# A change to a kernel

A Trainium2 kernel in raw Bass for eight cores. Each change is traced through the code before it is run; then its result is given, and at the end why.

## The inputs

From the reference program:

~~~python
kernel_name = 'mk_seq_postln_d1_jaxref_1024_7bf56a'
~~~

The reference program's inputs, by name, type and shape, before any split over the cores:

~~~text
L0_attn_h: float32 [8, 4096, 1024]
L0_attn_W_dkv: float32 [1024, 128]
L0_attn_b_dkv: float32 [128]
L0_attn_W_dq: float32 [1024, 128]
L0_attn_b_dq: float32 [128]
L0_attn_W_uk: float32 [128, 768]
L0_attn_b_uk: float32 [768]
L0_attn_W_uv: float32 [128, 1024]
L0_attn_b_uv: float32 [1024]
L0_attn_W_uq: float32 [128, 768]
L0_attn_b_uq: float32 [768]
L0_attn_W_qr: float32 [128, 256]
L0_attn_b_qr: float32 [256]
L0_attn_W_kr: float32 [1024, 256]
L0_attn_b_kr: float32 [256]
L0_attn_W_o: float32 [1024, 1024]
L0_attn_b_o: float32 [1024]
L0_ffn_kernel: float32 [1024, 1024]
L0_ffn_bias: float32 [1024]
L0_ffn_a: float32 [1024, 16]
L0_ffn_b: float32 [16, 1024]
~~~

## The kernel

This version passes the check below. Parts that the changes do not touch are left out, as marked.

~~~python
import numpy as np
import ml_dtypes
import concourse.bass as bass
import concourse.mybir as mybir
from concourse.bass_utils import run_bass_kernel_spmd
from contextlib import ExitStack
F32 = mybir.dt.float32
BF16 = mybir.dt.bfloat16
AF = mybir.ActivationFunctionType
ALU = mybir.AluOpType
AX = mybir.AxisListType
bfdt = ml_dtypes.bfloat16
D = 1024
H = 16
NP = H // 2
RANK = 16
MAGIC = 12582912.0
def _host_layout(inp, S):
    f32 = np.float32
    W_uq = np.asarray(inp["L0_attn_W_uq"], f32)
    W_uk = np.asarray(inp["L0_attn_W_uk"], f32)
    b_uq = np.asarray(inp["L0_attn_b_uq"], f32)
# ... lines 23 to 27 left out
    def cat_nope(W, b):
        Wc = np.zeros((W.shape[0], 128 * NP), f32)
        bc = np.zeros((128, NP), f32)
        for p in range(NP):
            Wc[:, 128 * p + 0:128 * p + 48] = W[:, 96 * p:96 * p + 48]
            Wc[:, 128 * p + 64:128 * p + 112] = W[:, 96 * p + 48:96 * p + 96]
            bc[0:48, p] = b[96 * p:96 * p + 48]
            bc[64:112, p] = b[96 * p + 48:96 * p + 96]
        return Wc, bc
    Wq_cat, bq_cat = cat_nope(W_uq, b_uq)
    Wk_cat, bk_cat = cat_nope(W_uk, b_uk)
    def jm(Wr, br):
        Wj = np.zeros((Wr.shape[0], 256), f32)
        bj = np.zeros((128, 2), f32)
        for h in range(16):
            for j in range(8):
                for blk in range(2):
                    Wj[:, 128 * blk + 16 * j + h] = Wr[:, 16 * h + 8 * blk + j]
                    bj[16 * j + h, blk] = br[16 * h + 8 * blk + j]
        return Wj, bj
# ... lines 48 to 80 left out
SEMS = (
    "ld_small", "ld_buv", "ld_wdkv", "ld_wdq", "ld_wkr", "ld_wk", "ld_wuv", "ld_wq", "ld_tail",
    "ld_ht0", "ld_ht1", "ld_ht2", "ld_ht3", "ld_tabk", "ld_tabq", "st_cq0", "st_cq1", "st_rk",
    "ld_krot", "ld_cq", "st_rqa", "st_rqc",
    "ld_qr0", "ld_qr1", "ld_qr2", "ld_qr3", "ld_qr4", "ld_qr5", "ld_qr6", "ld_qr7",
    "ld_rec", "st_wo", "st_wf", "ld_wj0", "ld_wj1", "st_max", "ld_max",
    "ld_wo0", "ld_wo1", "ld_wo2", "ld_wo3", "ld_wf0", "ld_wf1", "ld_wf2", "ld_wf3", "ld_wfk",
    "ld_x0", "ld_x1", "st_x0", "st_x1", "st_out0", "st_out1",
    "ld_xe0", "ld_xe1", "ld_xe2", "ld_xe3", "st_end",
    "init", "bias_in", "x1b_done", "bias_e",
    "mm_ckv", "mm_cq", "mm_kr", "mm_kn", "mm_v", "s_done", "pv_done", "mm_misc",
    "mm_oe", "tr_e", "mm_ze", "mm_fe",
    "ev_ckv", "ev_cq", "ev_kr", "ev_kn", "exp_done", "ln_act", "x1b_e", "x1t_e", "fin_e", "lnr_e",
    "rope_k", "ev_v", "rope_q", "ev_misc", "den_free", "rec_done", "nrm_done", "ln_dve",
    "wj_free", "wq1", "wqz", "wscl", "add_e", "bn_e", "mv_e", "x1_e", "z_e", "nb_e",
)
def build_program(S):
    NQT = S // 512
    NKC = S // 128
    NSP = S // 512
    NPAIR = NQT * NP
    NG = NPAIR * NKC
    TU = NP * NKC
    LAST = NQT - 1
    nc = bass.Bass("TRN2", target_bir_lowering=False)
    dr = {}
    def din(name, shape, dt=F32):
        dr[name] = nc.dram_tensor(name, list(shape), dt, kind="ExternalInput").ap()
# ... lines 109 to 133 left out
    out_d = nc.dram_tensor("out", [S, D], F32, kind="ExternalOutput").ap()
    def scratch(name, shape, dt):
        return nc.dram_tensor(name, list(shape), dt, kind="Internal").ap()
# ... lines 137 to 143 left out
    sbt = nc.alloc_sbuf_tensor
# ... lines 145 to 150 left out
    X = sbt("X", [128, 2048], F32)
# ... lines 152 to 169 left out
    bdkv_sb = sbt("bdkv_sb", [128, 1], F32)
    bdq_sb = sbt("bdq_sb", [128, 1], F32)
    bqc_sb = sbt("bqc_sb", [128, NP], F32)
    bkc_sb = sbt("bkc_sb", [128, NP], F32)
    bqr_sb = sbt("bqr_sb", [128, 2], F32)
    bkr_sb = sbt("bkr_sb", [128, 2], F32)
    eps_sb = sbt("eps_sb", [128, 1], F32)
    bns = sbt("bns", [128, 12], F32)
    mv = sbt("mv", [128, 2], F32)
    lnv = sbt("lnv", [128, 1], F32)
    rstd = sbt("rstd", [128, 1], F32)
    gmax = sbt("gmax", [128, 9], F32)
    scl = sbt("scl", [128, 3], F32)
    wjs = sbt("wjs", [128, 4 * 32], F32)
    assert nc.sbuf_bytes_remaining >= 0
    PS = nc.alloc_psum_tensor("PS", [128, 4096], F32)
    PSb = PS.ap().bitcast(BF16)
    def bank(b):
        return PS[:, 512 * b:512 * (b + 1)]
    def Xh(n, half):
        return X[:, 1024 * (n % 2) + 512 * half:1024 * (n % 2) + 512 * (half + 1)]
    def Xt(n):
        return X[:, 1024 * (n % 2):1024 * (n % 2 + 1)]
    def osb_pair(qt, p):
        o = 4096 * (qt % 2) + 512 * p
        return osb[:, o:o + 512]
    def osb_tok(qt, sub, c):
        o = 4096 * (qt % 2) + 512 * c + 128 * sub
        return osb[:, o:o + 128]
    def osb_sub(qt, sub):
        o = 4096 * (qt % 2)
        return osb[:, o:o + 4096].rearrange("p (c t) -> p c t", t=512)[
            :, :, 128 * sub:128 * (sub + 1)]
# ... lines 203 to 214 left out
    XE = [KsbF[:, 4096 + 1024 * i:4096 + 1024 * (i + 1)] for i in range(4)]
# ... lines 216 to 220 left out
    def at(tile, t, st):
        events.append((tile * 256 + t, len(events), st))
    for T in range(NQT):
        qt, nx = T - 1, T + 1
        tail, more = T > 0, nx < NQT
        seq = []
# ... lines 227 to 234 left out
        if more:
            for k in range(2):
                seq.append((106, ("qr", nx, k)))
            seq.append((112, ("qp", nx, 0)))
            seq.append((112, ("qp", nx, 1)))
        if tail:
            seq.append((114, ("tr", qt, 3)))
        if more:
            seq.append((112, ("qp", nx, 2)))
        if tail:
            for sub in range(4):
                seq.append((122, ("z", qt, sub)))
                for i in range(8):
                    seq.append((122, ("f", qt, sub, i // 4, i % 4)))
        if more:
            for p in range(3, 7):
                seq.append((32 * p + 34, ("qp", nx, p)))
        when = {}
        t = 0.0
        for lo, st in seq:
            t = max(t, lo)
            when[st] = 2 * int(t / 2 + 0.5)
            at(T, when[st], st)
            t += 2.8
        if more:
            at(T, 70.0, ("ql", nx))
            at(T, when["qr", nx, 1] + 1, ("rope", nx))
        if tail:
            ap_t = []
            for ph, kind in ((1, "o"), (2, "f")):
                for sub in range(4):
                    e = when[kind, qt, sub, 1, 3]
                    at(T, e + 2, ("la", qt, ph, sub))
                    at(T, e + 4, ("ap", qt, ph, sub))
                    ap_t.append(e + 4)
            for i in range(4):
                at(T, when["o", qt, 3, 1, i] + 0.1, ("wf", qt, i))
                at(T, when["f", qt, 3, 1, i] + 0.1, ("wo", qt, i))
            for n in range(8):
                at(T, ap_t[n - 2] + 4 if n >= 2 else 1.0 + n, ("xl", qt, 1 + n // 4, n % 4))
    for j in range(16):
        t = 16 + 7 * j if j < 8 else 96 + 10 * (j - 8)
        at(0, t, ("wj", j))
        at(0, (16 + 7 * (j - 2) if j < 10 else 96 + 10 * (j - 10)) + 2 if j >= 2 else 0.5, ("wl", j))
# ... lines 279 to 282 left out
    bg_at = {}
    misc_no = {}
    n_misc = 0
    for k in range(2):
        misc_no["qr", 0, k] = n_misc
        n_misc += 1
    for p in range(NP):
        misc_no["qp", 0, p] = n_misc
        n_misc += 1
    for tm, _, st in events:
        g = int(tm) // 256 * TU + int((tm % 256) * TU / 256)
        bg_at.setdefault(min(g, NG - 1), []).append(st)
    for g in sorted(bg_at):
        for st in bg_at[g]:
            if st[0] in ("qr", "qp", "tr", "z") or (st[0] in ("o", "f") and st[4] == 3):
                misc_no[st] = n_misc
                n_misc += 1
    def misc_of(st):
        return misc_no[st[:4] + (3,)] if st[0] in ("o", "f") else misc_no[st]
    def ln_no(qt, ph, sub):
        return 8 * qt + 4 * (ph - 1) + sub
    ep_at = {}
    for P in range(NPAIR):
        for k, off in enumerate((1, 2, 3, 4, 5, 5, 5 + max(1, NKC // 6))):
            ep_at.setdefault(min((P + 1) * NKC + off, NG), []).append((P, k))
    with ExitStack() as ctx:
        sem = {n: ctx.enter_context(nc.semaphore(n)) for n in SEMS}
        block = ctx.enter_context(nc.Block())
        ld_ht = [sem["ld_ht%d" % b] for b in range(4)]
        st_cq = (sem["st_cq0"], sem["st_cq1"])
        ld_qr = [sem["ld_qr%d" % p] for p in range(8)]
        ld_wj = (sem["ld_wj0"], sem["ld_wj1"])
        ld_wo = [sem["ld_wo%d" % c] for c in range(4)]
# ... lines 316 to 321 left out
        def _(sp):
# ... lines 323 to 326 left out
            def tables_k(s):
                if s:
                    sp.wait_ge(sem["rope_k"], 5 * s)
                sp.dma_start(out=kcos, in_=dr["cosT"][:, 512 * s:512 * (s + 1)]
                             ).then_inc(sem["ld_tabk"], 16)
                sp.dma_start(out=ksin, in_=dr["sinT"][:, 512 * s:512 * (s + 1)]
                             ).then_inc(sem["ld_tabk"], 16)
            def q_step(st):
                qt, par = st[1], st[1] % 2
                tau = 512 * qt
                if st[0] == "ql":
                    sp.wait_ge(st_cq[par], 16 * (qt // 2 + 1))
                    if qt:
                        sp.wait_ge(sem["mm_misc"], misc_no["qp", qt - 1, 7] + 1)
                        sp.wait_ge(sem["rope_q"], 5 * qt)
                    sp.dma_start(out=cq_sb[:, :], in_=cq_scr[:, tau:tau + 512]
# ... lines 343 to 347 left out
                if st[0] == "rope":
                    sp.wait_ge(sem["ev_misc"], misc_no["qr", qt, 1] + 1)
                    sp.dma_start(out=rotq_scr[128:256, 512 * par:512 * (par + 1)],
                                 in_=qrc[:, :]).then_inc(sem["st_rqc"], 16)
# ... lines 352 to 354 left out
                if st[0] == "qp":
                    p = st[2]
                    sp.wait_ge(sem["st_rqc"], 16 * (qt + 1))
                    sp.wait_ge(sem["st_rqa"], 16 * (qt + 1))
                    sp.wait_ge(sem["ev_misc"], misc_no[st] + 1)
                    for r0, hh in ((48, 2 * p), (112, 2 * p + 1)):
                        src = rotq_scr[:, 512 * par:512 * (par + 1)].rearrange(
# ... lines 362 to 367 left out
            for s in range(NSP):
                tau = 512 * s
                sp.wait_ge(sem["ev_kr"], 2 * s + 2)
                sp.dma_start(out=rotk_scr[128:256, tau:tau + 512], in_=krc
                             ).then_inc(sem["st_rk"], 16)
                sp.wait_ge(sem["ev_cq"], s + 1)
                sp.dma_start(out=cq_scr[:, tau:tau + 512], in_=cqst[s % 2]
                             ).then_inc(st_cq[s % 2], 16)
# ... lines 376 to 382 left out
                sp.wait_ge(sem["st_rk"], 32 * (s + 1))
                sp.wait_ge(sem["ev_kn"], 8 * (s + 1))
                for r0, odd in ((48, 0), (112, 1)):
                    src = rotk_scr[:, tau:tau + 512].rearrange(
# ... lines 387 to 393 left out
            def ep_step(P, k):
                if k == 5:
# ... lines 396 to 398 left out
                    for hh in range(2):
                        for q in range(2):
                            for r in range(2):
# ... lines 402 to 405 left out
                                ).then_inc(sem["ld_rec"], 16)
            def tail_step(st):
                if st[0] == "xl":
                    qt, ph, sub = st[1:]
                    n = ln_no(qt, ph, sub)
                    if n < 2:
                        sp.wait_ge(sem["wqz"], 8)
                    elif (n - 2) % 8 < 4:
                        sp.wait_ge(st_x[n % 2], 16 * (2 * ((n - 2) // 8) + (n - 2) % 4 // 2 + 1))
                        sp.wait_ge(sem["x1b_done"], 4 * ((n - 2) // 8) + (n - 2) % 4 + 1)
                    else:
                        sp.wait_ge(st_out[n % 2], 16 * (2 * ((n - 2) // 8) + (n - 2) % 4 // 2 + 1))
                    if ph == 1:
                        src = dr["h"][512 * qt + 128 * sub:512 * qt + 128 * (sub + 1), :]
                    else:
                        sp.wait_ge(st_x[sub % 2], 16 * (2 * qt + sub // 2 + 1))
                        src = x1_scr[128 * sub:128 * (sub + 1), :]
                    sp.dma_start(out=Xt(n), in_=src).then_inc(ld_x[n % 2], 16)
                if st[0] == "ap":
                    qt, ph, sub = st[1:]
                    n = ln_no(qt, ph, sub)
                    sp.wait_ge(sem["ln_dve"], 4 * n + 4)
                    if ph == 1:
                        sp.dma_start(out=x1_scr[128 * sub:128 * (sub + 1), :], in_=Xt(n)
                                     ).then_inc(st_x[n % 2], 16)
                    else:
                        sp.dma_start(out=out_d[512 * qt + 128 * sub:512 * qt + 128 * (sub + 1), :],
                                     in_=Xt(n)).then_inc(st_out[n % 2], 16)
                if st[0] == "wl":
                    j = st[1]
                    if j >= 10:
                        sp.wait_ge(sem["wqz"], j - 9)
                    elif j >= 2:
                        sp.wait_ge(sem["wj_free"], j - 1)
                    else:
                        sp.wait_ge(sem["mm_kr"], 2 * NSP)
                        sp.wait_ge(sem["mm_cq"], NSP)
                    sp.dma_start(out=Xt(j), in_=dr["W_ffn"][128 * (j % 8):128 * (j % 8 + 1), :]
                                 ).then_inc(ld_wj[j % 2], 16)
                if st[0] == "ws":
                    sp.wait_ge(sem["wscl"], 1)
                    sp.dma_start(out=max_scr[0:1, :], in_=gmax[:, 8:9]).then_inc(sem["st_max"], 16)
                    sp.wait_ge(sem["st_max"], 16)
                    sp.dma_start(out=wjs[:, :], in_=max_scr[0:1, :].partition_broadcast(128)
                                 ).then_inc(sem["ld_max"], 16)
                if st[0] == "wj" and st[1] >= 8:
                    c = st[1] - 8
                    sp.wait_ge(sem["wqz"], c + 1)
                    sp.dma_start(out=wf_p[:, 1024 * c:1024 * (c + 1)], in_=x1b[:, :]
                                 ).then_inc(sem["st_wf"], 16)
# ... lines 456 to 476 left out
            for i in range(4):
                for hf in range(2):
                    sp.wait_ge(sem["fin_e"], 2 * i + hf + 1)
                    sp.dma_start(out=out_d[512 * LAST + 128 * i:512 * LAST + 128 * (i + 1),
                                           512 * hf:512 * (hf + 1)],
# ... lines 482 to 486 left out
        def _(gp):
            gp.dma_start(out=wdkv_sb, in_=dr["W_dkv"].rearrange("(c p) n -> p c n", p=128)
                         ).then_inc(sem["ld_wdkv"], 16)
            def load_h(s):
                b = s % 4
                if s >= 4:
                    gp.wait_ge(sem["mm_cq"], s - 3)
                if s >= 2:
                    gp.wait_ge(ld_ht[(s - 2) % 4], 32 * ((s - 2) // 4 + 1))
                for k in range(2):
                    gp.dma_start(
                        out=hTb[b][:, 2048 * k:2048 * (k + 1)].rearrange("p (c t) -> p c t", t=512),
                        in_=dr["hT"][512 * k:512 * (k + 1), 512 * s:512 * (s + 1)].rearrange(
                            "(c p) t -> p c t", p=128)).then_inc(ld_ht[b], 16)
# ... lines 501 to 504 left out
            gp.dma_start(out=wdq_sb, in_=dr["W_dq"].rearrange("(c p) n -> p c n", p=128)
                         ).then_inc(sem["ld_wdq"], 16)
            gp.dma_start(out=wk_sb, in_=dr["Wk_cat"]).then_inc(sem["ld_wk"], 16)
            gp.dma_start(out=wuv_sb, in_=dr["W_uv"]).then_inc(sem["ld_wuv"], 16)
            gp.dma_start(out=buv_sb, in_=dr["b_uv"].partition_broadcast(128)
                         ).then_inc(sem["ld_buv"], 16)
            load_h(1)
            gp.dma_start(out=wq_sb[:, :], in_=dr["Wq_cat"]).then_inc(sem["ld_wq"], 16)
            gp.dma_start(out=wqr_sb[:, :], in_=dr["Wqr_jm"]).then_inc(sem["ld_wq"], 16)
            gp.memset(eps_sb[:, :], 1e-5).then_inc(sem["init"], 1)
            gp.memset(zb_sb[:, :], 0.0).then_inc(sem["init"], 1)
            gp.memset(ones_sb[:, :], 1.0).then_inc(sem["init"], 1)
            for s in range(2, NSP):
                load_h(s)
            gp.dma_start(out=a_sb[:, :].rearrange("p (c n) -> p c n", n=RANK),
                         in_=dr["a_l"].rearrange("(c p) n -> p c n", p=128)
                         ).then_inc(sem["ld_tail"], 16)
            gp.dma_start(out=bpad_sb[:, :], in_=dr["bpad"]).then_inc(sem["ld_tail"], 16)
            gp.wait_ge(sem["ld_krot"], 32 * NSP)
# ... lines 524 to 533 left out
            def tail_step(st):
                if st[0] == "xl":
                    qt, ph, sub = st[1:]
                    n = ln_no(qt, ph, sub)
                    if n == 0:
                        gp.wait_ge(sem["ld_tail"], 64)
                    gp.wait_ge(ld_x[n % 2], 16 * (n // 2 + 1))
                    gp.tensor_tensor(Xt(n), Xt(n), (bo_sb if ph == 1 else bf_sb)[:, :], op=ALU.add
                                     ).then_inc(sem["bias_in"], 1)
                if st[0] == "ap" and st[2] == 1:
                    qt, ph, sub = st[1:]
                    n = ln_no(qt, ph, sub)
                    gp.wait_ge(sem["ln_dve"], 4 * n + 4)
                    if n == 0:
                        gp.wait_ge(sem["st_wf"], 128)
                    elif sub:
                        gp.wait_ge(sem["mm_misc"], misc_no["tr", qt, sub - 1] + 1)
                    else:
                        gp.wait_ge(sem["mm_misc"], misc_no["tr", qt - 1, 3] + 1)
                    gp.tensor_copy(x1b[:, :], Xt(n)).then_inc(sem["x1b_done"], 1)
                if st[0] == "wo":
                    qt, c = st[1:]
                    if qt < 0:
                        gp.wait_ge(sem["st_wo"], 32)
                        gp.wait_ge(sem["mm_cq"], NSP)
                    else:
                        gp.wait_ge(sem["mm_misc"], misc_no["f", qt, 3, 1, 3] + 1)
                    gp.dma_start(out=wbuf[:, 2048 * c:2048 * (c + 1)],
                                 in_=wo_p[:, 2048 * c:2048 * (c + 1)]).then_inc(ld_wo[c], 16)
                if st[0] == "wf":
                    qt, c = st[1:]
                    gp.wait_ge(sem["st_wf"], 128)
                    gp.wait_ge(sem["mm_misc"], misc_no["o", qt, 3, 1, 3] + 1)
                    gp.dma_start(out=wbuf[:, 2048 * c:2048 * (c + 1)],
                                 in_=wf_p[:, 2048 * c:2048 * (c + 1)]).then_inc(ld_wf[c], 16)
            for g in range(NG):
                for st in bg_at.get(g, ()):
                    tail_step(st)
            gp.wait_ge(sem["pv_done"], NG)
            gp.memset(Vsb[:, 4096:4608], 0.0).then_inc(sem["init"], 1)
            for i in range(4):
                gp.wait_ge(ld_xe[i], 16)
                gp.wait_ge(sem["ld_tail"], 64)
                gp.tensor_tensor(XE[i], XE[i], bo_sb[:, :], op=ALU.add).then_inc(sem["bias_e"], 1)
            for i in range(4):
                gp.wait_ge(sem["x1_e"], i + 1)
                gp.tensor_tensor(XE[i], XE[i], bf_sb[:, :], op=ALU.add).then_inc(sem["bias_e"], 1)
        @block.tensor
        def _(pe):
            def q_step(st):
                qt = st[1]
                n = misc_no[st] if st[0] != "rope" else 0
                if st[0] == "qr":
# ... lines 587 to 594 left out
                    pe.matmul(bank(7), wqr_sb[:, 128 * blk:128 * (blk + 1)], cq_sb[:, :]
                              ).then_inc(sem["mm_misc"], 1)
                if st[0] == "qp":
                    p = st[2]
                    pe.wait_ge(sem["ev_misc"], n)
                    pe.matmul(bank(7), wq_sb[:, 128 * p:128 * (p + 1)], cq_sb[:, :]
                              ).then_inc(sem["mm_misc"], 1)
            for s in range(NSP):
                hT = hTb[s % 4]
# ... lines 604 to 607 left out
                else:
                    pe.wait_ge(sem["ev_ckv"], s)
                for c in range(8):
                    m = pe.matmul(bank(0), wdkv_sb[:, 128 * c:128 * (c + 1)],
# ... lines 612 to 615 left out
                else:
                    pe.wait_ge(sem["ev_kr"], 2 * s)
                for blk in range(2):
                    for c in range(8):
# ... lines 620 to 625 left out
                else:
                    pe.wait_ge(sem["ev_cq"], s)
                for c in range(8):
                    m = pe.matmul(bank(1), wdq_sb[:, 128 * c:128 * (c + 1)],
                                  hT[:, 512 * c:512 * (c + 1)], start=(c == 0), stop=(c == 7))
                m.then_inc(sem["mm_cq"], 1)
                pe.wait_ge(sem["ev_ckv"], s + 1)
                if s == 0:
                    pe.wait_ge(sem["ld_wk"], 16)
# ... lines 635 to 637 left out
                for k in range(8):
                    if 8 * s + k >= 2:
                        pe.wait_ge(sem["ev_kn"], 8 * s + k - 1)
                    pe.matmul(bank(4 + k % 2), wk_sb[:, 128 * k:128 * (k + 1)], ckv
                              ).then_inc(sem["mm_kn"], 1)
# ... lines 643 to 652 left out
            def tail_step(st):
                qt = st[1]
                if st[0] == "o":
                    sub, half, c2 = st[2:]
                    if c2 == 0:
                        pe.wait_ge(sem["ev_misc"], misc_of(st))
                    for c in (2 * c2, 2 * c2 + 1):
                        if sub == 0 and half == 0:
                            pe.wait_ge(sem["nrm_done"], NP * qt + c + 1)
                            if c % 2 == 0:
                                pe.wait_ge(ld_wo[c2], 16 * (qt + 1))
                        m = pe.matmul(bank(7), osb_tok(qt, sub, c),
                                      wbuf[:, 1024 * c + 512 * half:1024 * c + 512 * (half + 1)],
                                      start=(c == 0), stop=(c == 7))
                    if c2 == 3:
                        m.then_inc(sem["mm_misc"], 1)
                if st[0] == "tr":
                    sub = st[2]
                    pe.wait_ge(sem["ev_misc"], misc_no[st])
                    pe.wait_ge(sem["x1b_done"], 4 * qt + sub + 1)
                    for c in range(8):
                        t = pe.transpose(PSb[:, 7168 + 128 * c:7168 + 128 * (c + 1)],
                                         x1b[:, 128 * c:128 * (c + 1)], ident_sb[:, :])
                    t.then_inc(sem["mm_misc"], 1)
                if st[0] == "z":
                    sub = st[2]
                    pe.wait_ge(sem["ev_misc"], misc_no[st])
                    if qt == 0 and sub == 0:
                        pe.wait_ge(sem["ld_tail"], 64)
                    for c in range(8):
                        m = pe.matmul(PS[0:16, 3584:3712], a_sb[:, 16 * c:16 * (c + 1)],
                                      osb_tok(qt, sub, c), start=(c == 0), stop=(c == 7))
                    m.then_inc(sem["mm_misc"], 1)
                if st[0] == "f":
                    sub, half, c2 = st[2:]
                    if c2 == 0:
                        pe.wait_ge(sem["ev_misc"], misc_of(st))
                    if sub == 0 and half == 0:
                        pe.wait_ge(ld_wf[c2], 16 * (qt + 1))
                    for c in (2 * c2, 2 * c2 + 1):
                        pe.matmul(bank(7), osb_tok(qt, sub, c),
                                  wbuf[:, 1024 * c + 512 * half:1024 * c + 512 * (half + 1)],
                                  start=(c == 0), stop=False)
                    if c2 == 3:
                        pe.matmul(bank(7), zb_sb[:, :], bpad_sb[:, 512 * half:512 * (half + 1)],
                                  start=False, stop=True).then_inc(sem["mm_misc"], 1)
            def scores(g):
                qt, p, kc = g // TU, (g // NKC) % NP, g % NKC
                b0 = 1024 * (g % 2)
                if g == 0:
                    pe.wait_ge(sem["ev_ckv"], NSP)
                    pe.wait_ge(sem["ev_cq"], NSP)
                    pe.wait_ge(sem["ev_kr"], 2 * NSP)
                    pe.wait_ge(sem["ev_kn"], 8 * NSP)
                    pe.wait_ge(sem["ev_v"], 8 * NSP)
                    pe.wait_ge(sem["ld_krot"], 32 * NSP)
                if g >= 2:
                    pe.wait_ge(sem["exp_done"], g - 1)
                if kc == 0:
                    pe.wait_ge(ld_qr[p], 32 * (qt + 1))
                for hh in range(2):
                    rows = slice(64 * hh, 64 * (hh + 1))
                    k0 = S * p + 128 * kc
                    m = pe.matmul(PS[:, b0 + 512 * hh:b0 + 512 * (hh + 1)],
                                  Ksb[rows, k0:k0 + 128], Qsb[rows, 512 * p:512 * (p + 1)],
                                  tile_position=(64 * hh, 0))
                m.then_inc(sem["s_done"], 1)
            def values(g):
# ... lines 721 to 725 left out
                for u in (g, g + 1):
                    pe.wait_ge(sem["exp_done"], u + 1)
                    p0 = 1024 * (u % 4)
                    for j in range(4):
                        v0 = 1024 * (u % NKC) + 128 * p + 32 * j
                        pe.matmul(PS[32 * j:32 * (j + 1), b0:b0 + 512], Vsb[:, v0:v0 + 32],
                                  Psb[:, p0 + 512 * (j // 2):p0 + 512 * (j // 2 + 1)],
                                  start=first and u == g, stop=last and u > g)
                if g == 0:
                    pe.wait_ge(sem["init"], 3)
                if first and P:
                    pe.wait_ge(sem["den_free"], P)
                for u in (g, g + 1):
                    for j in range(4):
                        p0 = 1024 * (u % 4) + 256 * j
                        m = pe.matmul(PS[32 * j:32 * (j + 1), 3072:3328], ones_sb[:, :],
                                      Psb[:, p0:p0 + 256], start=first and u == g,
                                      stop=last and u > g)
                m.then_inc(sem["pv_done"], 2)
            for g in range(NG):
# ... lines 746 to 753 left out
            values(NG - 2)
            pe.wait_ge(sem["exp_done"], NG)
            pe.wait_ge(sem["ev_misc"], n_misc)
            for i in range(4):
# ... lines 758 to 767 left out
            def turn(i):
                pe.wait_ge(sem["x1b_e"], i + 1)
                pe.wait_ge(sem["add_e"], 2 * i + 2)
                for c in range(8):
                    t = pe.transpose(PSb[:, 2048 * i + 128 * c:2048 * i + 128 * (c + 1)],
                                     x1be[i][:, 128 * c:128 * (c + 1)], ident_sb[:, :])
                t.then_inc(sem["tr_e"], 1)
            def lora(i):
                b0 = 1024 * i + 512
                pe.wait_ge(sem["x1t_e"], i + 1)
                for c in range(8):
                    m = pe.matmul(PS[0:16, b0:b0 + 128], a_sb[:, 16 * c:16 * (c + 1)],
                                  osb_tok(LAST, i, c), start=(c == 0), stop=(c == 7))
                m.then_inc(sem["mm_ze"], 1)
# ... lines 782 to 802 left out
        def _(act):
            for s in range(NSP):
# ... lines 805 to 810 left out
                act.activation(ckv_sb[s % 2], bank(0), AF.Identity, bias=bdkv_sb[:, 0:1]
                               ).then_inc(sem["ev_ckv"], 1)
                if s:
                    act.wait_ge(sem["st_rk"], 32 * s)
                act.wait_ge(sem["mm_kr"], 2 * s + 1)
                act.activation(kra, bank(2), AF.Identity, bias=bkr_sb[:, 0:1]
                               ).then_inc(sem["ev_kr"], 1)
                act.wait_ge(sem["mm_kr"], 2 * s + 2)
                act.activation(krc, bank(3), AF.Identity, bias=bkr_sb[:, 1:2]
                               ).then_inc(sem["ev_kr"], 1)
                act.wait_ge(sem["mm_cq"], s + 1)
                if s >= 2:
                    act.wait_ge(st_cq[s % 2], 16 * (s // 2))
                act.activation(cqst[s % 2], bank(1), AF.Identity, bias=bdq_sb[:, 0:1]
                               ).then_inc(sem["ev_cq"], 1)
                for p in range(NP):
                    act.wait_ge(sem["mm_kn"], 8 * s + p + 1)
                    act.activation(Ksb[:, S * p + tau:S * p + tau + 512], bank(4 + p % 2),
                                   AF.Identity, bias=bkc_sb[:, p:p + 1]).then_inc(sem["ev_kn"], 1)
            def tail_step(st):
                if st[0] == "la":
                    n = ln_no(*st[1:])
                    act.wait_ge(sem["ln_dve"], 4 * n + 3)
                    act.activation(lnv[:, :], mv[:, 1:2], AF.Ln, bias=eps_sb[:, 0:1]
                                   ).then_inc(sem["ln_act"], 1)
                    act.wait_ge(sem["ln_act"], 2 * n + 1)
                    act.activation(rstd[:, :], lnv[:, :], AF.Exp, scale=-0.5
                                   ).then_inc(sem["ln_act"], 1)
            for g in range(NG):
                act.wait_ge(sem["s_done"], g + 1)
                if g >= 4:
                    act.wait_ge(sem["pv_done"], g - 3)
                if g == 0:
                    act.wait_ge(sem["init"], 3)
                act.activation(Psb[:, 1024 * (g % 4):1024 * (g % 4 + 1)],
                               PS[:, 1024 * (g % 2):1024 * (g % 2 + 1)],
                               AF.Exp, scale=0.125).then_inc(sem["exp_done"], 1)
                for st in bg_at.get(g, ()):
                    tail_step(st)
            cell = [wjs[:, 32 * i:32 * (i + 1)] for i in range(4)]
            def inv_std(i, ph):
                c0 = 16 * ph
                n = 4 * ph + i
                act.wait_ge(sem["mv_e"], n + 1)
                act.activation(cell[i][:, c0 + 14:c0 + 15], cell[i][:, c0 + 13:c0 + 14], AF.Ln,
                               bias=eps_sb[:, 0:1]).then_inc(sem["lnr_e"], 1)
                act.wait_ge(sem["lnr_e"], 2 * n + 1)
                act.activation(cell[i][:, c0 + 15:c0 + 16], cell[i][:, c0 + 14:c0 + 15], AF.Exp,
                               scale=-0.5).then_inc(sem["lnr_e"], 1)
            for i in range(5):
                if i < 4:
                    inv_std(i, 0)
                    act.wait_ge(sem["nb_e"], i + 1)
                    act.activation(x1be[i], XE[i], AF.Identity, bias=cell[i][:, 14:15],
                                   scale=cell[i][:, 15:16]).then_inc(sem["x1b_e"], 1)
                if i >= 1:
                    act.wait_ge(sem["tr_e"], i)
                    act.activation(osb_sub(LAST, i - 1),
                                   PSb[:, 2048 * (i - 1):2048 * (i - 1) + 1024].rearrange(
                                       "p (c t) -> p c t", t=128), AF.Copy
                                   ).then_inc(sem["x1t_e"], 1)
            for i in range(4):
                inv_std(i, 1)
                act.wait_ge(sem["nb_e"], 4 + i + 1)
                for hf in range(2):
                    act.activation(XE[i][:, 512 * hf:512 * (hf + 1)],
                                   XE[i][:, 512 * hf:512 * (hf + 1)], AF.Identity,
                                   bias=cell[i][:, 30:31], scale=cell[i][:, 31:32]
                                   ).then_inc(sem["fin_e"], 1)
        @block.vector
        def _(dve):
            def rotate(a, sw, cos, sin, name, n0):
                dve.tensor_copy(sw[0:64, :], a[64:128, :]).then_inc(sem[name], 1)
                dve.tensor_copy(sw[64:128, :], a[0:64, :]).then_inc(sem[name], 1)
                dve.wait_ge(sem[name], n0 + 2)
                dve.tensor_tensor(a, a, cos, op=ALU.mult).then_inc(sem[name], 1)
                dve.tensor_tensor(sw, sw, sin, op=ALU.mult).then_inc(sem[name], 1)
                dve.wait_ge(sem[name], n0 + 4)
                dve.tensor_tensor(a, a, sw, op=ALU.add).then_inc(sem[name], 1)
            def q_step(st):
                qt = st[1]
                if st[0] == "qr":
                    blk = st[2]
                    dve.wait_ge(sem["mm_misc"], misc_no[st] + 1)
                    if qt:
                        dve.wait_ge(sem["st_rqc" if blk else "st_rqa"], 16 * qt)
                    if qt == 0 and blk == 0:
                        dve.wait_ge(sem["ld_small"], 16 * 7)
                    dve.tensor_scalar((qrc if blk else qra)[:, :], bank(7), bqr_sb[:, blk:blk + 1],
                                      None, op0=ALU.add).then_inc(sem["ev_misc"], 1)
                if st[0] == "rope":
                    dve.wait_ge(sem["ld_tabq"], 32 * (qt + 1))
                    dve.wait_ge(sem["ev_misc"], misc_no["qr", qt, 0] + 1)
                    if qt:
                        dve.wait_ge(sem["rope_q"], 5 * qt)
                    rotate(qra[:, :], qrs[:, :], cos_sb[:, :], sin_sb[:, :], "rope_q", 5 * qt)
                if st[0] == "qp":
                    p = st[2]
                    dve.wait_ge(sem["mm_misc"], misc_no[st] + 1)
                    if qt:
                        dve.wait_ge(sem["s_done"], ((qt - 1) * NP + p + 1) * NKC)
                    dve.tensor_scalar(Qsb[:, 512 * p:512 * (p + 1)], bank(7), bqc_sb[:, p:p + 1],
                                      None, op0=ALU.add).then_inc(sem["ev_misc"], 1)
            for s in range(NSP):
                dve.wait_ge(sem["ev_kr"], 2 * s + 1)
                dve.wait_ge(sem["ld_tabk"], 32 * (s + 1))
                if s:
# ... lines 918 to 934 left out
            def ep_step(P, k):
                qt, p = P // NP, P % NP
                if k == 0:
                    dve.wait_ge(sem["pv_done"], (P + 1) * NKC)
                    if P:
                        dve.wait_ge(sem["ld_rec"], 128 * P)
                    dve.tensor_copy(rec[:, :], PS[:, 3072:3328]).then_inc(sem["den_free"], 1)
                if 1 <= k <= 4:
                    if k == 1:
                        dve.wait_ge(sem["den_free"], P + 1)
                    cols = slice(64 * (k - 1), 64 * k)
                    dve.reciprocal(rec[:, cols], rec[:, cols]).then_inc(sem["rec_done"], 1)
                if k == 6:
                    dve.wait_ge(sem["ld_rec"], 128 * (P + 1))
                    if qt >= 2 and p == 0:
                        dve.wait_ge(sem["mm_misc"], misc_no["f", qt - 2, 3, 1, 3] + 1)
                    dve.tensor_tensor(osb_pair(qt, p), bank(4 + P % 2), rbc[:, :], op=ALU.mult
                                      ).then_inc(sem["nrm_done"], 1)
            def stats(n, half):
                dve.wait_ge(sem["ln_dve"], 4 * n + half)
                dve.bn_stats(bns[:, 6 * half:6 * (half + 1)], Xh(n, half)).then_inc(sem["ln_dve"], 1)
                if half:
                    dve.wait_ge(sem["ln_dve"], 4 * n + 2)
                    dve.bn_aggr(mv[:, :], bns[:, :]).then_inc(sem["ln_dve"], 1)
            def tail_step(st):
                if st[0] in ("o", "f") and st[4] == 3:
                    qt, sub, half = st[1:4]
                    n = ln_no(qt, 1 if st[0] == "o" else 2, sub)
                    m = misc_of(st)
                    dve.wait_ge(sem["mm_misc"], m + 1)
                    dve.wait_ge(sem["bias_in"], n + 1)
                    dve.tensor_tensor(Xh(n, half), bank(7), Xh(n, half), op=ALU.add
                                      ).then_inc(sem["ev_misc"], 1)
                    dve.wait_ge(sem["ev_misc"], m + 1)
                    stats(n, half)
                if st[0] == "ap":
                    n = ln_no(*st[1:])
                    dve.wait_ge(sem["ln_act"], 2 * n + 2)
                    dve.tensor_scalar(Xt(n), Xt(n), mv[:, 0:1], rstd[:, 0:1], op0=ALU.subtract,
                                      op1=ALU.mult).then_inc(sem["ln_dve"], 1)
                if st[0] == "tr":
                    qt, sub = st[1:]
                    dve.wait_ge(sem["mm_misc"], misc_no[st] + 1)
                    dve.tensor_copy(osb_sub(qt, sub),
                                    PSb[:, 7168:8192].rearrange("p (c t) -> p c t", t=128)
                                    ).then_inc(sem["ev_misc"], 1)
                if st[0] == "z":
                    qt, sub = st[1:]
                    dve.wait_ge(sem["mm_misc"], misc_no[st] + 1)
                    if qt == 0 and sub == 0:
                        dve.wait_ge(sem["init"], 3)
                    dve.tensor_copy(zb_sb[0:16, :], PS[0:16, 3584:3712]).then_inc(sem["ev_misc"], 1)
                if st[0] == "wj":
                    j = st[1]
                    dve.wait_ge(ld_wj[j % 2], 16 * (j // 2 + 1))
                    if j < 8:
                        dve.tensor_reduce(gmax[:, j:j + 1], Xt(j), axis=AX.X, op=ALU.max,
                                          apply_absolute_value=True).then_inc(sem["wj_free"], 1)
                    if j == 7:
                        dve.wait_ge(sem["wj_free"], 8)
                        dve.tensor_reduce(gmax[:, 8:9], gmax[:, 0:8], axis=AX.X, op=ALU.max
                                          ).then_inc(sem["wscl"], 1)
                    if j >= 8:
                        dve.wait_ge(sem["wscl"], 4)
                        dve.tensor_scalar(Xt(j), Xt(j), scl[:, 2:3], MAGIC, op0=ALU.mult,
                                          op1=ALU.add).then_inc(sem["wq1"], 1)
                        dve.wait_ge(sem["wq1"], j - 7)
                        if j == 8:
                            dve.wait_ge(st_cq[0], 16 * ((NSP + 1) // 2))
                            dve.wait_ge(st_cq[1], 16 * (NSP // 2))
                        else:
                            dve.wait_ge(sem["st_wf"], 16 * (j - 8))
                        dve.tensor_scalar(x1b[:, :], Xt(j), MAGIC, scl[:, 1:2], op0=ALU.subtract,
                                          op1=ALU.mult).then_inc(sem["wqz"], 1)
                if st[0] == "ws":
                    dve.wait_ge(sem["ld_max"], 16)
                    dve.tensor_reduce(scl[:, 0:1], wjs[:, :], axis=AX.X, op=ALU.max
                                      ).then_inc(sem["wscl"], 1)
                    dve.wait_ge(sem["wscl"], 2)
                    dve.tensor_scalar(scl[:, 1:2], scl[:, 0:1], float(np.float32(1.0 / 7.0)), None,
                                      op0=ALU.mult).then_inc(sem["wscl"], 1)
                    dve.wait_ge(sem["wscl"], 3)
                    dve.reciprocal(scl[:, 2:3], scl[:, 1:2]).then_inc(sem["wscl"], 1)
# ... lines 1018 to 1025 left out
            cell = [wjs[:, 32 * i:32 * (i + 1)] for i in range(4)]
            def add_stats(i, ph):
                c0 = 16 * ph
                for half in range(2):
                    n = 8 * ph + 2 * i + half
                    hs = slice(512 * half, 512 * (half + 1))
                    dve.wait_ge(sem["mm_fe" if ph else "mm_oe"], 2 * i + half + 1)
                    dve.wait_ge(sem["bias_e"], 4 * ph + i + 1)
                    dve.tensor_tensor(XE[i][:, hs], bank(2 * i + half), XE[i][:, hs], op=ALU.add
                                      ).then_inc(sem["add_e"], 1)
                    dve.wait_ge(sem["add_e"], add_no[ph, i, half] + 1)
                    dve.bn_stats(cell[i][:, c0 + 6 * half:c0 + 6 * (half + 1)], XE[i][:, hs]
                                 ).then_inc(sem["bn_e"], 1)
                dve.wait_ge(sem["bn_e"], 2 * (4 * ph + i) + 2)
                dve.bn_aggr(cell[i][:, c0 + 12:c0 + 14], cell[i][:, c0:c0 + 12]
                            ).then_inc(sem["mv_e"], 1)
            add_no = {}
            def neg_mean(i, ph):
                c0 = 16 * ph
                n = 4 * ph + i
                dve.wait_ge(sem["lnr_e"], 2 * n + 2)
                dve.wait_ge(sem["mv_e"], n + 1)
                dve.tensor_scalar(cell[i][:, c0 + 14:c0 + 15], cell[i][:, c0 + 12:c0 + 13],
                                  cell[i][:, c0 + 15:c0 + 16], -1.0, op0=ALU.mult, op1=ALU.mult
                                  ).then_inc(sem["nb_e"], 1)
            def norm1(i):
                dve.wait_ge(sem["x1b_e"], i + 1)
                dve.tensor_scalar(XE[i], XE[i], cell[i][:, 12:13], cell[i][:, 15:16],
                                  op0=ALU.subtract, op1=ALU.mult).then_inc(sem["x1_e"], 1)
            def z_copy(i):
                dve.wait_ge(sem["mm_ze"], i + 1)
                if i == 0:
                    dve.wait_ge(sem["init"], 4)
                dve.tensor_copy(zbe[i][0:16, :], PS[0:16, 1024 * i + 512:1024 * i + 640]
                                ).then_inc(sem["z_e"], 1)
            order = [("a", 0, 0), ("b", 0, 0), ("a", 1, 0), ("n", 0), ("b", 1, 0), ("z", 0),
                     ("a", 2, 0), ("n", 1), ("b", 2, 0), ("a", 3, 0), ("n", 2), ("b", 3, 0),
                     ("z", 1), ("a", 0, 1), ("n", 3), ("b", 0, 1), ("z", 2), ("a", 1, 1), ("b", 1, 1),
                     ("z", 3), ("a", 2, 1), ("b", 2, 1), ("a", 3, 1), ("b", 3, 1)]
            n_add = 0
            for st in order:
                if st[0] == "a":
# ... lines 1068 to 1080 left out
def kernel(**inputs):
    h_all = np.asarray(inputs["L0_attn_h"], np.float32)
    B, S, _ = h_all.shape
# ... lines 1084 to 1096 left out
~~~

## The check

Each version is built for the chip and then run in the instruction-level simulator with its race detector on. The run must end, and the outputs must be finite and agree with the reference within bounds. A version can fail by a data race, a semaphore race, a deadlock, NaN or inf, wrong values, a read of memory that it has not written, or a refusal by the build. The simulator fills memory that was never written with NaN and refuses most reads of bytes that still belong to an earlier tile. The race detector takes semaphore waits and drains, with what follows from them, as order. Queue order serves between TensorE's matmuls and transposes, except in the row-tile case below; on another engine it does not order a compute instruction's write after an earlier compute instruction's read, whatever the distance. It also counts as data races, when nothing orders them, two engines on one PSUM bank and 32-partition quadrant, reads included; two matmuls from different row tiles of one tiling mode into one bank and quadrant; and two Pool instructions in which different Q7 cores both read or both write the same 16 partitions, the cores being counted from each operand's start partition. A wait on an engine's compute instruction covers its earlier compute instructions. Most reads of SBUF or PSUM bytes last written under another tensor's name are refused, padding included.

## Change 1, to the kernel above

~~~diff
--- before.py
+++ after.py
@@ -90,7 +90,7 @@
     "init", "bias_in", "x1b_done", "bias_e",
     "mm_ckv", "mm_cq", "mm_kr", "mm_kn", "mm_v", "s_done", "pv_done", "mm_misc",
     "mm_oe", "tr_e", "mm_ze", "mm_fe",
-    "ev_ckv", "ev_cq", "ev_kr", "ev_kn", "exp_done", "ln_act", "x1b_e", "x1t_e", "fin_e", "lnr_e",
+    "ev_ckv", "ev_cq", "ev_kr", "ev_kn", "exp_done", "ln_rstd", "x1b_e", "x1t_e", "fin_e", "lnr_e",
     "rope_k", "ev_v", "rope_q", "ev_misc", "den_free", "rec_done", "nrm_done", "ln_dve",
     "wj_free", "wq1", "wqz", "wscl", "add_e", "bn_e", "mv_e", "x1_e", "z_e", "nb_e",
 )
@@ -176,7 +176,8 @@
     eps_sb = sbt("eps_sb", [128, 1], F32)
     bns = sbt("bns", [128, 12], F32)
     mv = sbt("mv", [128, 2], F32)
-    lnv = sbt("lnv", [128, 1], F32)
+    vare = sbt("vare", [128, 1], F32)
+    half_sb = sbt("half_sb", [128, 1], F32)
     rstd = sbt("rstd", [128, 1], F32)
     gmax = sbt("gmax", [128, 9], F32)
     scl = sbt("scl", [128, 3], F32)
@@ -244,8 +245,9 @@
         if tail:
             for sub in range(4):
                 seq.append((122, ("z", qt, sub)))
-                for i in range(8):
-                    seq.append((122, ("f", qt, sub, i // 4, i % 4)))
+                for half in range(2):
+                    for i in range(5):
+                        seq.append((122, ("f", qt, sub, half, i)))
         if more:
             for p in range(3, 7):
                 seq.append((32 * p + 34, ("qp", nx, p)))
@@ -261,9 +263,9 @@
             at(T, when["qr", nx, 1] + 1, ("rope", nx))
         if tail:
             ap_t = []
-            for ph, kind in ((1, "o"), (2, "f")):
+            for ph, kind, i in ((1, "o", 3), (2, "f", 4)):
                 for sub in range(4):
-                    e = when[kind, qt, sub, 1, 3]
+                    e = when[kind, qt, sub, 1, i]
                     at(T, e + 2, ("la", qt, ph, sub))
                     at(T, e + 4, ("ap", qt, ph, sub))
                     ap_t.append(e + 4)
@@ -294,16 +296,17 @@
         bg_at.setdefault(min(g, NG - 1), []).append(st)
     for g in sorted(bg_at):
         for st in bg_at[g]:
-            if st[0] in ("qr", "qp", "tr", "z") or (st[0] in ("o", "f") and st[4] == 3):
+            if st[0] in ("qr", "qp", "tr", "z") or (st[0], st[-1]) in (("o", 3), ("f", 4)):
                 misc_no[st] = n_misc
                 n_misc += 1
     def misc_of(st):
-        return misc_no[st[:4] + (3,)] if st[0] in ("o", "f") else misc_no[st]
+        last = {"o": 3, "f": 4}
+        return misc_no[st[:4] + (last[st[0]],)] if st[0] in last else misc_no[st]
     def ln_no(qt, ph, sub):
         return 8 * qt + 4 * (ph - 1) + sub
     ep_at = {}
     for P in range(NPAIR):
-        for k, off in enumerate((1, 2, 3, 4, 5, 5, 5 + max(1, NKC // 6))):
+        for k, off in enumerate((1, 2, 3, 4, 5, 5, 5 + max(1, NKC // 4 - 1))):
             ep_at.setdefault(min((P + 1) * NKC + off, NG), []).append((P, k))
     with ExitStack() as ctx:
         sem = {n: ctx.enter_context(nc.semaphore(n)) for n in SEMS}
@@ -511,6 +514,7 @@
             load_h(1)
             gp.dma_start(out=wq_sb[:, :], in_=dr["Wq_cat"]).then_inc(sem["ld_wq"], 16)
             gp.dma_start(out=wqr_sb[:, :], in_=dr["Wqr_jm"]).then_inc(sem["ld_wq"], 16)
+            gp.memset(half_sb[:, :], -0.5).then_inc(sem["init"], 1)
             gp.memset(eps_sb[:, :], 1e-5).then_inc(sem["init"], 1)
             gp.memset(zb_sb[:, :], 0.0).then_inc(sem["init"], 1)
             gp.memset(ones_sb[:, :], 1.0).then_inc(sem["init"], 1)
@@ -540,6 +544,16 @@
                     gp.wait_ge(ld_x[n % 2], 16 * (n // 2 + 1))
                     gp.tensor_tensor(Xt(n), Xt(n), (bo_sb if ph == 1 else bf_sb)[:, :], op=ALU.add
                                      ).then_inc(sem["bias_in"], 1)
+                if st[0] == "la":
+                    n = ln_no(*st[1:])
+                    if n == 0:
+                        gp.wait_ge(sem["init"], 4)
+                    gp.wait_ge(sem["ln_dve"], 4 * n + 3)
+                    gp.tensor_tensor(vare[:, :], mv[:, 1:2], eps_sb[:, 0:1], op=ALU.add
+                                     ).then_inc(sem["ln_rstd"], 1)
+                    gp.wait_ge(sem["ln_rstd"], 2 * n + 1)
+                    gp.tensor_tensor(rstd[:, :], vare[:, :], half_sb[:, :], op=ALU.pow
+                                     ).then_inc(sem["ln_rstd"], 1)
                 if st[0] == "ap" and st[2] == 1:
                     qt, ph, sub = st[1:]
                     n = ln_no(qt, ph, sub)
@@ -557,7 +571,7 @@
                         gp.wait_ge(sem["st_wo"], 32)
                         gp.wait_ge(sem["mm_cq"], NSP)
                     else:
-                        gp.wait_ge(sem["mm_misc"], misc_no["f", qt, 3, 1, 3] + 1)
+                        gp.wait_ge(sem["mm_misc"], misc_no["f", qt, 3, 1, 4] + 1)
                     gp.dma_start(out=wbuf[:, 2048 * c:2048 * (c + 1)],
                                  in_=wo_p[:, 2048 * c:2048 * (c + 1)]).then_inc(ld_wo[c], 16)
                 if st[0] == "wf":
@@ -687,13 +701,13 @@
                     sub, half, c2 = st[2:]
                     if c2 == 0:
                         pe.wait_ge(sem["ev_misc"], misc_of(st))
-                    if sub == 0 and half == 0:
+                    if sub == 0 and half == 0 and c2 < 4:
                         pe.wait_ge(ld_wf[c2], 16 * (qt + 1))
-                    for c in (2 * c2, 2 * c2 + 1):
+                    for c in range(2 * c2, min(8, 2 * c2 + 2)):
                         pe.matmul(bank(7), osb_tok(qt, sub, c),
                                   wbuf[:, 1024 * c + 512 * half:1024 * c + 512 * (half + 1)],
                                   start=(c == 0), stop=False)
-                    if c2 == 3:
+                    if c2 == 4:
                         pe.matmul(bank(7), zb_sb[:, :], bpad_sb[:, 512 * half:512 * (half + 1)],
                                   start=False, stop=True).then_inc(sem["mm_misc"], 1)
             def scores(g):
@@ -732,7 +746,7 @@
                                   Psb[:, p0 + 512 * (j // 2):p0 + 512 * (j // 2 + 1)],
                                   start=first and u == g, stop=last and u > g)
                 if g == 0:
-                    pe.wait_ge(sem["init"], 3)
+                    pe.wait_ge(sem["init"], 4)
                 if first and P:
                     pe.wait_ge(sem["den_free"], P)
                 for u in (g, g + 1):
@@ -827,26 +841,15 @@
                     act.wait_ge(sem["mm_kn"], 8 * s + p + 1)
                     act.activation(Ksb[:, S * p + tau:S * p + tau + 512], bank(4 + p % 2),
                                    AF.Identity, bias=bkc_sb[:, p:p + 1]).then_inc(sem["ev_kn"], 1)
-            def tail_step(st):
-                if st[0] == "la":
-                    n = ln_no(*st[1:])
-                    act.wait_ge(sem["ln_dve"], 4 * n + 3)
-                    act.activation(lnv[:, :], mv[:, 1:2], AF.Ln, bias=eps_sb[:, 0:1]
-                                   ).then_inc(sem["ln_act"], 1)
-                    act.wait_ge(sem["ln_act"], 2 * n + 1)
-                    act.activation(rstd[:, :], lnv[:, :], AF.Exp, scale=-0.5
-                                   ).then_inc(sem["ln_act"], 1)
             for g in range(NG):
                 act.wait_ge(sem["s_done"], g + 1)
                 if g >= 4:
                     act.wait_ge(sem["pv_done"], g - 3)
                 if g == 0:
-                    act.wait_ge(sem["init"], 3)
+                    act.wait_ge(sem["init"], 4)
                 act.activation(Psb[:, 1024 * (g % 4):1024 * (g % 4 + 1)],
                                PS[:, 1024 * (g % 2):1024 * (g % 2 + 1)],
                                AF.Exp, scale=0.125).then_inc(sem["exp_done"], 1)
-                for st in bg_at.get(g, ()):
-                    tail_step(st)
             cell = [wjs[:, 32 * i:32 * (i + 1)] for i in range(4)]
             def inv_std(i, ph):
                 c0 = 16 * ph
@@ -947,7 +950,7 @@
                 if k == 6:
                     dve.wait_ge(sem["ld_rec"], 128 * (P + 1))
                     if qt >= 2 and p == 0:
-                        dve.wait_ge(sem["mm_misc"], misc_no["f", qt - 2, 3, 1, 3] + 1)
+                        dve.wait_ge(sem["mm_misc"], misc_no["f", qt - 2, 3, 1, 4] + 1)
                     dve.tensor_tensor(osb_pair(qt, p), bank(4 + P % 2), rbc[:, :], op=ALU.mult
                                       ).then_inc(sem["nrm_done"], 1)
             def stats(n, half):
@@ -957,7 +960,7 @@
                     dve.wait_ge(sem["ln_dve"], 4 * n + 2)
                     dve.bn_aggr(mv[:, :], bns[:, :]).then_inc(sem["ln_dve"], 1)
             def tail_step(st):
-                if st[0] in ("o", "f") and st[4] == 3:
+                if (st[0], st[-1]) in (("o", 3), ("f", 4)):
                     qt, sub, half = st[1:4]
                     n = ln_no(qt, 1 if st[0] == "o" else 2, sub)
                     m = misc_of(st)
@@ -969,7 +972,7 @@
                     stats(n, half)
                 if st[0] == "ap":
                     n = ln_no(*st[1:])
-                    dve.wait_ge(sem["ln_act"], 2 * n + 2)
+                    dve.wait_ge(sem["ln_rstd"], 2 * n + 2)
                     dve.tensor_scalar(Xt(n), Xt(n), mv[:, 0:1], rstd[:, 0:1], op0=ALU.subtract,
                                       op1=ALU.mult).then_inc(sem["ln_dve"], 1)
                 if st[0] == "tr":
@@ -982,7 +985,7 @@
                     qt, sub = st[1:]
                     dve.wait_ge(sem["mm_misc"], misc_no[st] + 1)
                     if qt == 0 and sub == 0:
-                        dve.wait_ge(sem["init"], 3)
+                        dve.wait_ge(sem["init"], 4)
                     dve.tensor_copy(zb_sb[0:16, :], PS[0:16, 3584:3712]).then_inc(sem["ev_misc"], 1)
                 if st[0] == "wj":
                     j = st[1]
@@ -1055,7 +1058,7 @@
             def z_copy(i):
                 dve.wait_ge(sem["mm_ze"], i + 1)
                 if i == 0:
-                    dve.wait_ge(sem["init"], 4)
+                    dve.wait_ge(sem["init"], 5)
                 dve.tensor_copy(zbe[i][0:16, :], PS[0:16, 1024 * i + 512:1024 * i + 640]
                                 ).then_inc(sem["z_e"], 1)
             order = [("a", 0, 0), ("b", 0, 0), ("a", 1, 0), ("n", 0), ("b", 1, 0), ("z", 0),
~~~

### Trace

**Step 1. The diff in order.**
- SEMS: `ln_act` becomes `ln_rstd`.
- SBUF: `lnv` becomes `vare`; `half_sb` [128,1] F32 is added.
- Schedule: each `f` half has five steps (i = 0..4) instead of four; `la`/`ap` for `f` are keyed on i = 4.
- `misc_no` and `misc_of`: the counted `f` step is 4.
- `ep_at`: the last offset becomes `5 + max(1, NKC // 4 - 1)`.
- Pool: memset of `half_sb`, one more `init`; new `la` step (add, then pow); the `wo` wait uses f index 4.
- PE: `f` c2 = 4 does only the bpad matmul on bank 7; `init` wait 3 to 4.
- ACT: the `la` steps go; `init` wait 4.
- DVE: f index 4 in the k == 6 wait and in `tail_step`; the `ap` wait is on `ln_rstd`; `init` waits 4 and 5.

**Step 2. Sizes.** `kernel` takes S from `h_all.shape`, and `L0_attn_h` is [8, 4096, 1024], so S = 4096: NQT 8, NKC 32, TU 256, NG 2048. The SBUF growth is one [128,1] tensor, so no sum is needed.

**Step 3. `init` counts.** Pool increments for half, eps, zb and ones give 4; the memset of `Vsb[:, 4096:4608]` gives 5. PE `values(0)`, ACT g == 0 and DVE `z` wait 4; `z_copy` waits 5. Can the fifth increment come before a wait for 4? It follows `gp.wait_ge(sem["pv_done"], NG)`. PE's wait precedes its `pv_done` increments, ACT's precedes exp 0, which PE awaits, and DVE's precedes the `ev_misc` of z, which the next PE step awaits. It is ordered.

**Step 4. Names.** `lnv` and `ln_act` have no printed user left. `half_sb` is written by the memset and first read at `la` n = 0 after `gp.wait_ge(sem["init"], 4)`, which covers `eps_sb` as well.

**Step 5. Operands of the new Pool ops.** All are SBUF F32 [128,1] from partition 0, so Pool touches no PSUM. `ALU.pow` as a two-tensor Pool op: the Trainium skill does not say which ALU ops Pool's elementwise kernel takes. No printed rule refuses it. The base is var + 1e-5, positive, and the exponent is -0.5, giving the same value as exp(-0.5 ln(var + eps)). What remains is a modest build risk.

**Step 6. Read after write on Pool.** For n = 0: wait `ln_dve` 3 (two `bn_stats`, one `bn_aggr`), add, `ln_rstd` 1, wait 1, pow, `ln_rstd` 2. DVE `ap` waits 2. For n = 5: wait 23, increments to 11 and 12, DVE waits 12. A middle trip agrees.

**Step 7. Write after read.** Queue order on Pool does not cover add(n) overwriting `vare` read by pow(n-1). But `ln_dve` 4n+3 needs stats(n, 0), which waits for 4n, hence `ap`(n-1), which waited `ln_rstd` 2n, raised by pow(n-1). The same chain protects `rstd` against DVE's `ap`(n-1) read. For `mv`, bn_aggr(n+1) lies behind `ln_dve` 4n+4, hence behind pow(n) and its add. All three close. Increments of `ln_rstd` come from Pool alone, and those for n+1 follow DVE's wait for n by the same chain.

**Step 8. The `f` group.** c2 = 3 runs c = 6, 7; c2 = 4 runs `range(8, 8)`, which is empty, then the bpad matmul with stop and increment. `ld_wf[4]` would be out of range, but `c2 < 4` guards it. Can another bank 7 user come between c2 = 3 and 4? Bank 7 steps in `seq` get monotone times, ties keep insertion order, and the five `f` steps are adjacent. DVE reads bank 7 only after `mm_misc`, now raised at c2 = 4. `zb_sb` is refilled by the next z only after that z's matmul, which itself waits for the `ev_misc` of the last f half, so its write follows this matmul's read.

**Step 9. Schedule length.** There are 44 z/f steps instead of 36, 22.4 units more. If the hidden head ends by 106: qr 106, 108.8; qp 112, 114.8; tr 117.6; qp 120.4; z 123.2; last f 243.6; qp 3..6 at 246.4, 249.2, 252, 254.8. The last rounds to 254, below 256. A later head would push a qp into the next tile, still well before `scores` needs p = 6. `la` n = 7 falls at 246 and `ap` at 248, before the next tile's xl at 257 and 258.

**Step 10. Does `la` on Pool make a cycle?** `la`(n) needs stats(n), which needs `bias_in` n+1 from Pool's own xl(n). Inside a tile xl(n) is at e(n-2) + 8 and la(n) at e(n) + 2; subs are at least 22 units apart, so xl(n) is earlier. xl(n+1), at e(n-1) + 8, is also before la(n). In phase 1 Pool already waited `ln_dve` 4n+4 at `ap`. In phase 2, `wo` sits at f(3,1,i) + 0.1 and waits for f(3,1,4); those PE steps need `ev_misc` and the `bias_in` of xl 7, issued earlier. `la` of sub 2 precedes `wo`; `la` of sub 3 follows it. No cycle.

**Step 11. The epilogue offset.** With NKC = 32, `NKC // 6` = 5 and `NKC // 4 - 1` = 7, so k = 6 moves from 10 to 12. Bank 4 + P % 2 is reused by pair P+2, which starts at (P+2)·32, after (P+1)·32 + 12. The next k = 0 is at offset 33. The k = 5 reload waits and values' reuse wait are left out.

**Step 12. First `o` after a tile edge.** PE's o(sub 0, c2 = 3) waits for `nrm_done` of pair 7, now at DVE offset 12. If DVE reached its o step first it would wait for PE for ever. The `o` start time and DVE's main loop are left out. A head of 32 o and 3 tr steps takes 98 units; starting near 8 puts c2 = 3 at about 16, g offset 16, after offset 12, and a later start clears it too. This stays open on left-out lines; the printed ones show no failure.

**Step 13. Removed ACT block.** Its waits were on `ln_dve` and its own results. ACT's closing writes wait for `mv_e`, `nb_e` and `tr_e`; `nb_e` and `mv_e` come after all of DVE's tail work, so nothing relied on the old waits. DVE's wait at k == 6 for f(qt-2, 3, 1, 4) concerns a step near 244 of the previous tile, ahead of offset 44 in this one.

**Step 14. Weighing.** The forecast is a pass. The riskiest new access is Pool's write of `vare`/`rstd` over the previous row block's reads; `gp.wait_ge(sem["ln_dve"], 4 * n + 3)` closes it through `ap`(n-1). What is left is a deadlock at offset 12 through unseen lines, then a refusal of `pow`.

Verdict before the run: it passes the check (chance of passing: 77 in 100).

### Result

The version passed the check. It also gave the right result on a Trainium2 chip.

## Why change 1 passed

A near version was refused by the build:

~~~text
AssertionError: tensor_scalar on nc.gpsimd: op0=add and op1=pow must each be one of bypass, add, subtract, mult, max, min, is_equal, is_gt, is_ge, is_le, is_lt, the Pool engine's TENSOR_SCALAR op set (neuron-cc: NCC_IXCG966 "Instruction engine check failed (Pool)"; a bit-vector op pair is a Vector-engine-only form there, NCC_IBIR766). not_equal and the bit-vector ops run on nc.vector.tensor_scalar; divide, pow, mod and abs_max on neither engine's tensor_scalar
  line 1080, in kernel: nc = build_program(S)
  line 487, in build_program: @block.gpsimd
  line 577, in _: tail_step(st)
  line 547, in tail_step: gp.tensor_scalar(rstd[:, :], mv[:, 1:2], 1e-5, -0.5, op0=ALU.add, op1=ALU.pow
~~~

From that version to this one (the hunks that bear on the fault; 5 others are left out):

~~~diff
--- before.py
+++ after.py
@@ -177,4 +177,6 @@
     bns = sbt("bns", [128, 12], F32)
     mv = sbt("mv", [128, 2], F32)
+    vare = sbt("vare", [128, 1], F32)
+    half_sb = sbt("half_sb", [128, 1], F32)
     rstd = sbt("rstd", [128, 1], F32)
     gmax = sbt("gmax", [128, 9], F32)
@@ -513,4 +515,5 @@
             gp.dma_start(out=wq_sb[:, :], in_=dr["Wq_cat"]).then_inc(sem["ld_wq"], 16)
             gp.dma_start(out=wqr_sb[:, :], in_=dr["Wqr_jm"]).then_inc(sem["ld_wq"], 16)
+            gp.memset(half_sb[:, :], -0.5).then_inc(sem["init"], 1)
             gp.memset(eps_sb[:, :], 1e-5).then_inc(sem["init"], 1)
             gp.memset(zb_sb[:, :], 0.0).then_inc(sem["init"], 1)
@@ -544,6 +547,11 @@
                 if st[0] == "la":
                     n = ln_no(*st[1:])
+                    if n == 0:
+                        gp.wait_ge(sem["init"], 4)
                     gp.wait_ge(sem["ln_dve"], 4 * n + 3)
-                    gp.tensor_scalar(rstd[:, :], mv[:, 1:2], 1e-5, -0.5, op0=ALU.add, op1=ALU.pow
+                    gp.tensor_tensor(vare[:, :], mv[:, 1:2], eps_sb[:, 0:1], op=ALU.add
+                                     ).then_inc(sem["ln_rstd"], 1)
+                    gp.wait_ge(sem["ln_rstd"], 2 * n + 1)
+                    gp.tensor_tensor(rstd[:, :], vare[:, :], half_sb[:, :], op=ALU.pow
                                      ).then_inc(sem["ln_rstd"], 1)
                 if st[0] == "ap" and st[2] == 1:
@@ -965,5 +973,5 @@
                 if st[0] == "ap":
                     n = ln_no(*st[1:])
-                    dve.wait_ge(sem["ln_rstd"], n + 1)
+                    dve.wait_ge(sem["ln_rstd"], 2 * n + 2)
                     dve.tensor_scalar(Xt(n), Xt(n), mv[:, 0:1], rstd[:, 0:1], op0=ALU.subtract,
                                       op1=ALU.mult).then_inc(sem["ln_dve"], 1)
~~~

The place that could most easily have broken is `rstd` on Pool. The near version formed it in one `gp.tensor_scalar(rstd[:, :], mv[:, 1:2], 1e-5, -0.5, op0=ALU.add, op1=ALU.pow` and the build refused it: the message says that Pool's `tensor_scalar` takes no `pow`, and that `pow` runs on neither engine's `tensor_scalar`. That deciding rule comes from the message. This version uses two `gp.tensor_tensor` instructions, the second `gp.tensor_tensor(rstd[:, :], vare[:, :], half_sb[:, :], op=ALU.pow`. The build took it, and the simulator and a Trainium2 chip gave the right result.

The split needs `vare` and `half_sb`. `gp.wait_ge(sem["init"], 4)` puts all four memsets before the first `la`. `gp.wait_ge(sem["ln_rstd"], 2 * n + 1)` puts the add before the pow, and DVE waits for `2 * n + 2`, so for n = 0 it waits for 2.

Overwriting is ordered too: `gp.wait_ge(sem["ln_dve"], 4 * n + 3)` needs `stats(n, 0)`, which waits for 4n, the increment of `ap`(n-1). That step waited for both increments of the previous `la`, so the old reads of `vare` and `rstd` are over.

The trace in hindsight. The forecast was right. Steps 5 to 7 decided it: legal operands, the `ln_rstd` counts, and the chain through `ap`(n-1). The counts recompute: n = 5 waits `ln_dve` 23 and raises `ln_rstd` to 11 and 12; 44 z/f steps replace 36; the last `qp` rounds to 254. Step 5 left open whether Pool's `tensor_tensor` takes `pow`; the result settles that it does. Steps 11 and 12 rested on left-out lines of `values`, `ep_step` and DVE's main loop; the passing run shows no deadlock at the moved k = 6 step. Step 9 assumed that the hidden head ends by 106.

To carry over. When a computation moves to Pool, check each ALU op against the instruction form that carries it: here `pow` was refused in `tensor_scalar` and accepted in `tensor_tensor`. If one instruction becomes two, recount the semaphore at every waiter and trace what ends the old reads of the intermediate.
